# A change to a kernel

A Trainium2 kernel in raw Bass. Each change is traced through the code before it is run; then its result is given, and at the end why.

## The inputs

The reference program's inputs, by name, type and shape:

~~~text
x: float32 [4, 1024, 512]
cond_2048: float32 [4, 1024]
cond_1024: float32 [4, 512]
L0_cond_norm1_g: float32 [512]
L0_cond_norm1_b: float32 [512]
L0_cond_norm2_g: float32 [512]
L0_cond_norm2_b: float32 [512]
L0_cond_Wx: float32 [1024, 512]
L0_cond_bx: float32 [1024]
L0_cond_Wz: float32 [1024, 512]
L0_cond_bz: float32 [1024]
L0_cond_Wf: float32 [512, 1024]
L0_cond_bf: float32 [512]
L0_cond_Wada: float32 [1536, 1024]
L0_cond_bada: float32 [1536]
L0_cond_Wc1: float32 [1024, 1024]
L0_cond_bc1: float32 [1024]
L0_cond_Wc2: float32 [1024, 1024]
L0_cond_bc2: float32 [1024]
L0_cond_Wdbc1: float32 [96, 1024]
L0_cond_Wdt1: float32 [1024, 64]
L0_cond_bdt1: float32 [1024]
L0_cond_Alog1: float32 [1024, 16]
L0_cond_Dp1: float32 [1024]
L0_cond_Wdbc2: float32 [96, 1024]
L0_cond_Wdt2: float32 [1024, 64]
L0_cond_bdt2: float32 [1024]
L0_cond_Alog2: float32 [1024, 16]
L0_cond_Dp2: float32 [1024]
~~~

## The kernel

This version passes the check below. Parts that the changes do not touch are left out, as marked.

~~~python
import math
import concourse.bass as bass
from concourse import mybir
from contextlib import ExitStack
fp32 = mybir.dt.float32
ALU = mybir.AluOpType
ACT = mybir.ActivationFunctionType
B, S, D, E, N, R = 4, 1024, 512, 1024, 16, 64
P = 128
TC = 512
NC = B * S // TC
DT = D // P
ET = E // P
KE = E // P
TB = TC // P
RD = R + 2 * N
# ... lines 17 to 19 left out
NU = 2 * B * ET
def setup_kernel(nc, t, scratch):
    with ExitStack() as ctx:
        def sb(name, shape):
            return ctx.enter_context(nc.sbuf_tensor(name, shape, fp32))
        def sem(name):
            return ctx.enter_context(nc.semaphore(name))
# ... lines 27 to 29 left out
        wz = sb("wz", [P, KE, D])
# ... lines 31 to 54 left out
        ps = [ctx.enter_context(nc.psum_tensor(f"ps{i}", [P, TC], fp32)) for i in range(8)]
# ... lines 56 to 82 left out
        def _(sp):
# ... lines 84 to 113 left out
            for f in range(NF):
# ... lines 115 to 119 left out
                if f in (1, 2):
                    half = slice((f - 1) * KE // 2, f * KE // 2)
# ... lines 122 to 142 left out
        def _(pool):
# ... lines 144 to 153 left out
            with pool.Fori(0, NC // 2) as b:
                for k in range(2):
# ... lines 156 to 162 left out
                    for j in range(TB):
                        last = nc.gpsimd.tensor_tensor(xsk[:, j, :], xin[:, k, j, :], bfb[:], ALU.add)
# ... lines 165 to 223 left out
        def _(dve):
# ... lines 225 to 243 left out
            nc.vector.tensor_tensor(rows[:, 6, :], ps[7][0:B, :], rows[:, 6, :], ALU.add).then_inc(row_step, 1)
            dve.wait_ge(gs_in, 16)
            def normalise(c, b, k):
                for half in range(2):
                    for j in range(TB):
                        if half == 0 and j == 0:
                            dve.wait_ge(x_in[k], 16 * (b + 1))
                        if half == 1:
                            dve.wait_ge(x1_ready, TB * c + j + 1)
                        nc.vector.bn_stats(st[:, j, :], xin[:, k, j, :]).then_inc(stats_step, 1)
                    dve.wait_ge(stats_step, 16 * c + 8 * half + TB)
# ... lines 255 to 257 left out
                    dve.wait_ge(stats_step, 16 * c + 8 * half + 8)
                    nc.vector.tensor_scalar(ve[:], mv[:, :, 1], EPS, None, ALU.add).then_inc(ve_ready, 1)
                    if half == 0:
                        for j in range(TB):
                            nc.vector.scalar_tensor_tensor(out=xin[:, k, j, :], in0=xin[:, k, j, :], scalar=mv[:, j, 0:1],
                                                           in1=gain[:], op0=ALU.subtract, op1=ALU.mult).then_inc(n1_ready, 1)
                        dve.wait_ge(rs_ready, 2 * c + 1)
                        for j in range(TB):
                            dve.wait_ge(n1_ready, TB * c + j + 1)
                            nc.vector.scalar_tensor_tensor(out=xin[:, k, j, :], in0=xin[:, k, j, :], scalar=rs[:, j:j + 1],
                                                           in1=shift[:], op0=ALU.mult, op1=ALU.add).then_inc(x1_ready, 1)
                    else:
                        dve.wait_ge(rs_ready, 2 * c + 2)
                        for j in range(TB):
                            nc.vector.tensor_scalar(xn2[:, bass.ds(TB * c + j, 1), :], xin[:, k, j, :], mv[:, j, 0:1],
                                                    rs[:, j:j + 1], ALU.subtract, ALU.mult).then_inc(n2_ready, 1)
            with dve.Fori(0, NC // 2) as b:
# ... lines 275 to 280 left out
            nc.vector.tensor_copy(wproj[:, 1].rearrange("p a r -> p (a r)"), ps[6][:, 0:DT * RD]).then_inc(proj_ready[1], 1)
            nc.vector.tensor_copy(dbias[:, 1:2], ps[6][0:RD, DT * RD:DT * RD + 1]).then_inc(proj_ready[1], 1)
            dve.wait_ge(proj_ready[1], 2)
            dve.wait_ge(bcz_ready, NF)
            nc.vector.tensor_scalar(par[:, 0, :, PBX], par[:, 0, :, PBX], -LOW, None, ALU.add).then_inc(par_ready, 1)
            nc.vector.tensor_tensor(par[:, :, :, PZD], par[:, :, :, PBZ], par[:, :, :, PDP],
                                    ALU.mult).then_inc(par_ready, 1)
            for c in range(NC):
# ... lines 289 to 291 left out
                nc.vector.tensor_scalar(dbo[:, 1, :], ps[c % 2][0:RD, :], dbias[:, 1:2], None,
                                        ALU.add).then_inc(dbo_ready[1], 1)
        @block.tensor
        def _(pe):
            def modulate():
                pe.wait_ge(silu_ready, 1)
                pe.wait_ge(wada_in, 32)
                for m in range(2):
                    for k in range(KE):
                        last = nc.tensor.matmul(ps[6 + m][0:B, :], ct[:, k * B:(k + 1) * B], wada[:, k, m * D:(m + 1) * D],
                                                start=(k == 0), stop=(k == KE - 1))
                    last.then_inc(ada_mm, 1)
                pe.wait_ge(row_step, 1)
                for k in range(KE):
                    last = nc.tensor.matmul(ps[7][0:B, :], ct[:, k * B:(k + 1) * B], wada[:, k, 2 * D:3 * D],
                                            start=(k == 0), stop=(k == KE - 1))
                last.then_inc(ada_mm, 1)
            def transposed(f):
# ... lines 310 to 313 left out
                for k in range(DT):
                    last = nc.tensor.matmul(ps[2 + f % 2][:, k * P:(k + 1) * P], wcz[:, f % 2, k * P:(k + 1) * P],
                                            ident[:], start=True, stop=True, is_transpose=True)
                for k in range(DT):
# ... lines 318 to 321 left out
                last = nc.tensor.matmul(ps[5 + d][0:RD, DT * RD:DT * RD + 1], wdbc[:, d, e, :],
                                        par[:, d, e, PBZ:PBZ + 1], start=False, stop=(e == ET - 1),
                                        skip_group_check=True)
                last.then_inc(wczt_mm, 1)
            def transpose_tokens(c, d):
                pe.wait_ge(n2_ready, TB * (c + 1))
                if c + d > 0:
                    pe.wait_ge(xnt_ready, DT * c + d)
                for j in range(TB):
                    last = nc.tensor.matmul(ps[7][:, j * P:(j + 1) * P], xn2[:, TB * c + j, d * P:(d + 1) * P],
                                            ident[:], start=True, stop=True, is_transpose=True)
                last.then_inc(xnt_mm, 1)
            def project(d, c, bank):
                for k in range(DT):
                    last = nc.tensor.matmul(bank[0:RD, :], wproj[:, d, k, :], xn_tile(c, k),
                                            start=(k == 0), stop=(k == DT - 1))
                last.then_inc(dbc_mm[d], 1)
            pe.wait_ge(wz_in, 16)
            pe.wait_ge(id_ready, 2)
            for f in range(NF + 1):
# ... lines 342 to 347 left out
                for k in range(KE):
                    if f < NF:
                        last = nc.tensor.matmul(ps[f % 2][:], wct[:, f % 2, k, :], wz[:, k, :],
                                                start=(k == 0), stop=(k == KE - 1))
                        if k == KE - 1:
                            last.then_inc(fold_mm, 1)
# ... lines 354 to 361 left out
                if f < NF:
                    for k in range(KE):
                        last = nc.tensor.matmul(ps[4][:, f:f + 1], wct[:, f % 2, k, :], bz[:, k:k + 1],
                                                start=(k == 0), stop=(k == KE - 1), skip_group_check=True)
                    last.then_inc(bias_mm, 1)
                if f >= FX:
                    c = f - FX
                    pe.wait_ge(proj_ready[0], 2)
                    pe.wait_ge(xnt_ready, DT * (c + 1))
                    if c >= 1:
                        pe.wait_ge(dbo_ready[0], c)
                    project(0, c, ps[5])
            pe.wait_ge(wcz_ready, NF)
            pe.wait_ge(proj_ready[1], 2)
            for c in range(NC):
                if c >= 2:
                    pe.wait_ge(dbo_ready[1], c - 1)
                project(1, c, ps[c % 2])
# ... lines 380 to 383 left out
HR = 4
DR = 3
BR = 3
# ... lines 387 to 389 left out
def before(kinds, q):
    return sum(KINDS.count(x) * (q // N) + KINDS[:q % N].count(x) for x in kinds)
POOLED = [q for q in range(NU * N) if kind(q) != "A"]
TURNED = [q for q in range(NU * N) if kind(q) == "A"]
def inflow_step(i):
    return max(POOLED[i - DR] + 1, POOLED[i] // N * N - 2)
INFLOWS_AT = {q: [i for i in range(DR, len(POOLED)) if inflow_step(i) == q] for q in range(NU * N)}
def ssm_kernel(nc, t, scratch):
    with ExitStack() as ctx:
        def sb(name, shape):
            return ctx.enter_context(nc.sbuf_tensor(name, shape, fp32))
        def sem(name):
            return ctx.enter_context(nc.semaphore(name))
        ident, par = t["ident"], t["par_sb"]
        cres = sb("cres", [P, N, S])
        bst = sb("bst", [P, BR, S])
        dbu = sb("dbu", [P, DR, S])
        hbuf = sb("hbuf", [P, HR, S])
        xn = sb("xn", [P, 2, DT, TC])
        dl = sb("dl", [KD, S])
        delta, du = (sb(n, [P, 2, S]) for n in ("delta", "du"))
        soft, ud, yrd, silu, ybuf, dec, dut = (sb(n, [P, S]) for n in (
            "soft", "ud", "yrd", "silu", "ybuf", "dec", "dut"))
        abuf = sb("abuf", [P, 2, S])
        bt = sb("bt", [P, 2, ET, N])
        wf = sb("wf", [P, ET, D])
        wz = sb("wzs", [P, 2, D])
        wdt = sb("wdt", [KD, 2, P])
        wx = sb("wx", [P, D])
        skip, xres, gateb = (sb(n, [P, D]) for n in ("skip", "xres", "gateb"))
        y = ctx.enter_context(nc.psum_tensor("y", [P, S], fp32))
        slot = [ctx.enter_context(nc.psum_tensor(f"slot{i}", [P, S], fp32)) for i in range(2)]
# ... lines 422 to 428 stand in the diff
        turned, bt_mm, dut_mm, scaled, bt_ready, dut_ready = (sem(n) for n in (
            "turned", "bt_mm", "dut_mm", "scaled", "bt_ready", "dut_ready"))
        ones_ready, dps_mm, z_mm, mx_mm, ytr_mm, ud_mm, summed, proj_mm = (sem(n) for n in (
            "ones_ready", "dps_mm", "z_mm", "mx_mm", "ytr_mm", "ud_mm", "summed", "proj_mm"))
        soft_step, soft_ready, ud_ready, decay_ready, y_read, sig_step, sig_ready = (sem(n) for n in (
            "soft_step", "soft_ready", "ud_ready", "decay_ready", "y_read", "sig_step", "sig_ready"))
        delta_ready, du_ready, scanned, dve_prod, silu_ready, gated, proj_read = (sem(n) for n in (
            "delta_ready", "du_ready", "scanned", "dve_prod", "silu_ready", "gated", "proj_read"))
        pool_b, pool_prod, res_step, out_ready = (sem(n) for n in ("pool_b", "pool_prod", "res_step", "out_ready"))
        block = ctx.enter_context(nc.Block())
        TAIL = (B - 1) * ET
# ... lines 440 to 443 left out
        def pair(k):
            return k // (2 * ET) * ET + k % ET
        def half(h):
            return slice(h * TC, (h + 1) * TC)
# ... lines 448 to 455 left out
        def projection_of(k):
            return (k // (2 * ET) - 1) * ET + k % ET if gates(k) and k >= 2 * ET else None
        def wait_scanned_out(eng, q):
            if kind(q) == "V":
                eng.wait_ge(dve_prod, before("V", q + 1))
            else:
                eng.wait_ge(scanned, q + 1)
        def wait_product(eng, q):
            if kind(q) == "V":
                eng.wait_ge(dve_prod, before("V", q + 1))
# ... lines 466 to 485 stand in the diff
                sp.dma_start(wz[:, k % 2, :], scratch["wz"][wtile(k)]).then_inc(unit_in[k % 2], 16)
                sp.dma_start(wdt[:, k % 2, :], t["wdtT"][wtile(k)]).then_inc(unit_in[k % 2], 16)
            def load_dl(g):
                for h in range(2):
                    sp.dma_start(dl[0:R, half(h)], scratch["dl"][g % 2, g // 2 * 2 + h]).then_inc(dl_in, 16)
                sp.dma_start(dl[R:R + N, :], scratch["bc"][g % 2, g // 2, 0:N, :]).then_inc(dl_in, 16)
            def load_tokens(b, h):
                sp.dma_start(xn[:, h], scratch["xn"][2 * b + h]).then_inc(xn_in[h], 16)
            def load_b(i):
                q = POOLED[i]
                g = q // SEQ
                sp.dma_start(bst[:, i % BR, :],
                             scratch["bc"][g % 2, g // 2, q % N, :].partition_broadcast(P)).then_inc(b_in[i % BR], 16)
            def load_c(g, n):
                sp.dma_start(cres[:, n, :],
                             scratch["bc"][g % 2, g // 2, N + n, :].partition_broadcast(P)).then_inc(c_in[n], 16)
# ... lines 502 to 517 stand in the diff
            def load_gated(i, landed):
                sp.dma_start(yp_tile(i), scratch["yg"][i // ET].rearrange("e p t -> p e t")[
                    :, :, i % ET * P:(i % ET + 1) * P]).then_inc(landed, 16)
            def store_gated(k):
                sp.wait_ge(gated, 2 * pair(k) + 2)
                sp.dma_start(scratch["yg"][k // (2 * ET), k % ET], ybuf[:]).then_inc(yg_out, 16)
# ... lines 524 to 529 stand in the diff
            for h in range(2):
# ... lines 531 to 541 stand in the diff
                block_before = projection_of(k - 1) if k > 0 else None
                for c in range(N):
                    q = N * k + c
                    if kind(q) != "A" and before("VP", q) + BR < len(POOLED):
# ... lines 546 to 551 stand in the diff
                    if c == 0 and backward(k) and e == ET - 1 and k + 1 < NU:
                        for h in range(2):
                            sp.wait_ge(z_mm, 2 * k + h + 1)
# ... lines 555 to 562 stand in the diff
                        sp.dma_start(wx[:], t["wxT"][e]).then_inc(wx_in, 16)
                    if c == 5 and k > 0 and not backward(k - 1):
                        sp.wait_ge(y_read, k)
                        sp.dma_start(scratch["yf"][pair(k - 1)], yrd[:]).then_inc(y_out, 16)
                    if c == 5 and k > 0 and has_mx(k - 1) and not backward(k - 1):
                        sp.wait_ge(silu_ready, 2 * mx_index(k - 1) + 2)
                        sp.dma_start(scratch["si"][pair(k - 1)], silu[:]).then_inc(si_out, 16)
                    if c == 6 and e == ET - 2 and k + 2 < NU:
                        sp.wait_ge(dps_mm, 2 * (k + 2))
                        load_dl((k + 2) // ET)
                    if c == 6 and block_before is not None:
                        store_result(block_before)
                    if c == 10 and gates(k):
                        store_gated(k - 1)
                        if backward(k):
                            sp.wait_ge(si_out, 16 * (ET - 1) * (b + 1))
                            sp.dma_start(silu[:], scratch["si"][pair(k)]).then_inc(si_in, 16)
# ... lines 580 to 590 stand in the diff
                        wait_product(sp, q - 5)
                        load_c(k // ET + 1, c - 5)
# ... lines 593 to 616 stand in the diff
            def delta_product(k):
                pe.wait_ge(unit_in[k % 2], 32 * (k // 2 + 1))
                pe.wait_ge(dl_in, 48 * (k // ET + 1))
                for h in range(2):
                    if k >= 2 and has_mx(k - 2):
                        pe.wait_ge(silu_ready, 2 * mx_index(k - 2) + h + 1)
                    elif k >= 2 and h == 0 and projection_of(k - 2) is not None:
                        pe.wait_ge(proj_read, projection_of(k - 2) + 1)
                    elif k >= 1:
                        pe.wait_ge(dut_ready, 2 * k - 1 + h)
                    nc.tensor.matmul(mb[h][:], wdt[:, k % 2, :], dl[:, half(h)], start=True, stop=True).then_inc(dps_mm, 1)
            def z_part(k, h, ks):
                if 0 in ks:
                    pe.wait_ge(xn_in[h], 16 * (k // (2 * ET) + 1))
                    if k > 0 and gates(k - 1):
                        pe.wait_ge(gated, 2 * pair(k - 2) + h + 1)
                    else:
                        pe.wait_ge(delta_ready, 2 * k + h + 1)
                for i in ks:
                    last = nc.tensor.matmul(mb[h][:], wz[:, k % 2, i * P:(i + 1) * P], xn[:, h, i, :],
                                            start=(i == 0), stop=(i == DT - 1))
                if DT - 1 in ks:
                    last.then_inc(z_mm, 1)
            def mx_part(k, h, ks):
                if 0 in ks:
                    pe.wait_ge(wx_in, 16 * (mx_index(k) + 1))
                    pe.wait_ge(dut_ready, 2 * (k + 1) + h + 1)
                for i in ks:
                    last = nc.tensor.matmul(mb[h][:], wx[:, i * P:(i + 1) * P], xn[:, h, i, :],
                                            start=(i == 0), stop=(i == DT - 1))
                if DT - 1 in ks:
                    last.then_inc(mx_mm, 1)
            def skip_terms(k):
                pe.wait_ge(ud_ready, 2 * k + 2)
                if k > 0:
                    pe.wait_ge(y_read, k)
                for j in range(ET):
                    last = nc.tensor.matmul(y[:, j * P:(j + 1) * P], ud[:, j * P:(j + 1) * P], ident[:],
                                            start=(j % TB == 0), stop=False, is_transpose=True, skip_group_check=True)
                last.then_inc(ud_mm, 1)
            def sum_chunk(q):
                wait_product(pe, q)
                for j in range(ET):
                    last = nc.tensor.matmul(y[:, j * P:(j + 1) * P], hbuf[:, q % HR, j * P:(j + 1) * P], ident[:],
                                            start=False, stop=(q % N == N - 1), is_transpose=True,
                                            skip_group_check=True)
                last.then_inc(summed, 1)
            def turn_inflow(q):
                a = before("A", q)
                pe.wait_ge(scaled, 2 * (a + 1))
                wait_scanned_out(pe, q - 2)
                for j in range(ET):
                    last = nc.tensor.matmul(slot[q % 2][:, j * P:(j + 1) * P], abuf[:, a % 2, j * P:(j + 1) * P],
                                            ident[:], start=True, stop=True, is_transpose=True)
                last.then_inc(turned, 1)
            def turn_b(g):
                pe.wait_ge(du_ready, 2 * ET * g + 1)
                pe.wait_ge(dl_in, 48 * (g + 1))
                for j in range(ET):
                    last = nc.tensor.matmul(mb[0][:, j * N:(j + 1) * N], dl[R:R + N, j * P:(j + 1) * P],
                                            ident[R:R + N, R:R + N], start=True, stop=True, is_transpose=True)
                last.then_inc(bt_mm, 1)
            def turn_du(k, h):
                pe.wait_ge(du_ready, 2 * k + h + 1)
                if h == 0 and k % ET == 0:
                    pe.wait_ge(bt_ready, k // ET + 1)
                for j in range(TB):
                    last = nc.tensor.matmul(mb[h][:, j * P:(j + 1) * P],
                                            du[:, k % 2, (TB * h + j) * P:(TB * h + j + 1) * P], ident[:],
                                            start=True, stop=True, is_transpose=True)
                last.then_inc(dut_mm, 1)
# ... lines 688 to 708 stand in the diff
            def project(i, bank, es):
                if 0 in es:
                    wait_loaded(pe, i)
                    pe.wait_ge(wf_in, 16)
                for e in es:
# ... lines 714 to 725 stand in the diff
                z_part(0, h, range(DT))
            turn_b(0)
            for h in range(2):
                turn_du(0, h)
            for k in range(NU):
                e, zs = k % ET, z_step(k)
                new_b = (k + 1) % ET == 0
                for c in range(N):
                    q = N * k + c
                    if kind(q) == "A":
                        turn_inflow(q)
                    if c == 3:
                        if k + 1 < NU:
# ... lines 739 to 742 left out
                    if c == 0 and k > 0 and has_mx(k - 1):
                        mx_part(k - 1, 1, range(2, DT))
                    if c == 0 and k > 0 and projection_of(k - 1) is not None:
                        project(projection_of(k - 1), mb[0], range(ET // 2, ET))
                    if c == 7 and gates(k):
                        transpose_y(k - 1)
                    if k + 1 < NU:
                        if zs <= c < zs + 4:
                            z_part(k + 1, (c - zs) // 2, range((c - zs) % 2 * 2, (c - zs) % 2 * 2 + 2))
                        if c == zs + 4 and new_b:
                            turn_b((k + 1) // ET)
                        if c == (zs + 5 if new_b else zs + 4):
                            turn_du(k + 1, 0)
                        if c == zs + 6:
# ... lines 757 to 774 stand in the diff
            def softplus_start(k):
                if k > 0:
                    act.wait_ge(delta_ready, 2 * k)
                if k >= 2 and has_mx(k - 2):
                    act.wait_ge(silu_ready, 2 * mx_index(k - 2) + 2)
                for h in range(2):
                    act.wait_ge(dps_mm, 2 * k + h + 1)
                    nc.scalar.activation(soft[:, half(h)], mb[h][:], ACT.Abs).then_inc(soft_step, 1)
                act.wait_ge(soft_step, 3 * k + 2)
                nc.scalar.activation(soft[:], soft[:], ACT.Exp, scale=-1.0).then_inc(soft_step, 1)
            def softplus_end(k):
                act.wait_ge(soft_step, 3 * k + 3)
                nc.scalar.activation(soft[:], soft[:], ACT.Ln, bias=1.0).then_inc(soft_ready, 1)
            def skip_half(k, h):
                f = wtile(k)
                act.wait_ge(z_mm, 2 * k + h + 1)
                if k > 0:
                    act.wait_ge(ud_mm, k)
                nc.scalar.activation(ud[:, half(h)], mb[h][:], ACT.Identity, scale=par[:, f // ET, f % ET, PDP:PDP + 1],
                                     bias=par[:, f // ET, f % ET, PZD:PZD + 1]).then_inc(ud_ready, 1)
            def sigmoid_half(k, h):
                i = 2 * mx_index(k) + h
                act.wait_ge(mx_mm, i + 1)
                nc.scalar.activation(soft[:, half(h)], mb[h][:], ACT.Relu,
                                     bias=par[:, 0, k % ET, PBX:PBX + 1]).then_inc(sig_step, 1)
                act.wait_ge(sig_step, 3 * i + 1)
                nc.scalar.activation(soft[:, half(h)], soft[:, half(h)], ACT.Exp, scale=-1.0).then_inc(sig_step, 1)
                act.wait_ge(sig_step, 3 * i + 2)
                nc.scalar.activation(soft[:, half(h)], soft[:, half(h)], ACT.Ln, scale=math.exp(-LOW),
                                     bias=1.0).then_inc(sig_step, 1)
                act.wait_ge(sig_step, 3 * i + 3)
                nc.scalar.activation(soft[:, half(h)], soft[:, half(h)], ACT.Exp, scale=-1.0).then_inc(sig_ready, 1)
            def copy_y(k):
                act.wait_ge(summed, N * (k + 1))
                if k > 0 and backward(k - 1):
                    act.wait_ge(ytr_mm, 2 * pair(k - 1) + 2)
                elif k > 0:
                    act.wait_ge(y_out, 16 * (pair(k - 1) + 1))
                nc.scalar.activation(yrd[:], y[:], ACT.Copy).then_inc(y_read, 1)
            def scale_half(q, h):
                a, g, n = before("A", q), q // SEQ, q % N
                act.wait_ge(dut_ready, 2 * (q // N) + h + 1)
# ... lines 817 to 819 left out
                for j in range(TB * h, TB * h + TB):
                    last = nc.scalar.activation(abuf[:, a % 2, j * P:(j + 1) * P], dut[:, j * P:(j + 1) * P],
                                                ACT.Copy, scale=bt[:, g % 2, j, n:n + 1])
                last.then_inc(scaled, 1)
            def copy_bt(g):
                act.wait_ge(bt_mm, g + 1)
                nc.scalar.activation(bt[:, g % 2].rearrange("p e n -> p (e n)"), mb[0][:, 0:ET * N],
                                     ACT.Copy).then_inc(bt_ready, 1)
            def copy_dut(k, h):
                act.wait_ge(dut_mm, 2 * k + h + 1)
                if k > 0:
                    act.wait_ge(scaled, len(SCALE_STEPS) * k - 1 + h)
                nc.scalar.activation(dut[:, half(h)], mb[h][:], ACT.Copy).then_inc(dut_ready, 1)
# ... lines 833 to 839 left out
            for k in range(NU):
                f, zs = wtile(k), z_step(k)
                new_b = (k + 1) % ET == 0
                for c in range(N):
# ... lines 844 to 846 left out
                    if kind(q) == "A":
                        if before("A", q) > 0:
                            act.wait_ge(scanned, TURNED[before("A", q) - 1] + 1)
                        decays = dec[:]
                    else:
                        if q >= 2:
                            wait_scanned_out(act, q - 2)
                        decays = slot[q % 2][:]
                    nc.scalar.activation(decays, delta[:, k % 2, :], ACT.Exp,
                                         scale=par[:, f // ET, f % ET, PA + c:PA + c + 1]).then_inc(decay_ready, 1)
# ... lines 857 to 862 left out
                    if k + 1 < NU:
# ... lines 864 to 877 left out
            copy_y(NU - 1)
        @block.gpsimd
        def _(pool):
            nc.gpsimd.memset(dl[R:KD, :], 1.0).then_inc(ones_ready, 1)
            def inflow(i):
                q = POOLED[i]
                k = q // N
                pool.wait_ge(b_in[i % BR], 16 * (i // BR + 1))
                pool.wait_ge(du_ready, 2 * k + 2)
                if i >= DR:
                    pool.wait_ge(scanned, POOLED[i - DR] + 1)
                nc.gpsimd.tensor_tensor(dbu[:, i % DR, :], bst[:, i % BR, :], du[:, k % 2, :], ALU.mult).then_inc(pool_b, 1)
            def product(q):
                pool.wait_ge(c_in[q % N], 16 * (q // SEQ + 1))
                pool.wait_ge(scanned, q + 1)
                nc.gpsimd.tensor_tensor(hbuf[:, q % HR, :], hbuf[:, q % HR, :], cres[:, q % N, :],
                                        ALU.mult).then_inc(pool_prod, 1)
            def finish_result(i):
                pool.wait_ge(proj_read, i + 1)
                pool.wait_ge(gate_in, 16 * (i // ET + 1))
                nc.gpsimd.tensor_tensor(skip_tile(i), skip_tile(i), gateb[:], ALU.mult).then_inc(res_step, 1)
                pool.wait_ge(res_step, i + 1)
                wait_loaded(pool, i)
                nc.gpsimd.tensor_tensor(skip_tile(i), skip_tile(i), x_tile(i), ALU.add).then_inc(out_ready, 1)
            for i in range(DR):
                inflow(i)
            for k in range(NU):
                for c in range(N):
                    q = N * k + c
                    if q >= 1 and kind(q - 1) != "V":
                        product(q - 1)
                    for i in INFLOWS_AT[q]:
# ... lines 910 to 919 stand in the diff
                dve.wait_ge(soft_ready, k + 1)
                if k >= 2:
                    dve.wait_ge(decay_ready, N * (k - 1))
                for h in range(2):
                    nc.vector.scalar_tensor_tensor(out=delta[:, k % 2, half(h)], in0=mb[h][:], scalar=0.0,
                                                   in1=soft[:, half(h)], op0=ALU.max, op1=ALU.add).then_inc(delta_ready, 1)
            def inflow_half(k, h):
                f = wtile(k)
                dve.wait_ge(ud_ready, 2 * k + h + 1)
                dve.wait_ge(delta_ready, 2 * k + h + 1)
                if k >= 2:
                    dve.wait_ge(pool_b, before("VP", N * (k - 1)))
                    dve.wait_ge(dut_mm, 2 * (k - 1))
                nc.vector.scalar_tensor_tensor(out=du[:, k % 2, half(h)], in0=mb[h][:],
                                               scalar=par[:, f // ET, f % ET, PBZ:PBZ + 1],
                                               in1=delta[:, k % 2, half(h)], op0=ALU.add, op1=ALU.mult).then_inc(du_ready, 1)
            def silu_half(k, h):
# ... lines 937 to 939 left out
                    if stored > 0:
                        dve.wait_ge(si_out, 16 * stored)
                nc.vector.scalar_tensor_tensor(out=silu[:, half(h)], in0=mb[h][:],
                                               scalar=par[:, 1, k % ET, PBX:PBX + 1],
                                               in1=soft[:, half(h)], op0=ALU.add, op1=ALU.mult).then_inc(silu_ready, 1)
            def gate_y(k):
                b, e = k // (2 * ET), k % ET
                if e > 0:
# ... lines 948 to 958 stand in the diff
                nc.vector.tensor_tensor(skip_tile(i), bank[:], skip_tile(i), ALU.add).then_inc(proj_read, 1)
            finish_delta(0)
            for h in range(2):
                inflow_half(0, h)
            for k in range(NU):
                zs = z_step(k)
                step = -1 if backward(k) else 1
                for c in range(N):
                    q = N * k + c
                    dve.wait_ge(decay_ready, q + 1)
                    if kind(q) == "A":
                        dve.wait_ge(turned, before("A", q + 1))
                        decays, inflows = dec, slot[q % 2]
                    else:
                        dve.wait_ge(pool_b, before("VP", q + 1))
                        decays, inflows = slot[q % 2], dbu[:, before("VP", q) % DR, :]
                    if q >= HR:
                        dve.wait_ge(summed, q - HR + 1)
                    h = slot[q % 2] if kind(q) == "V" else hbuf[:, q % HR, :]
                    nc.vector.tensor_tensor_scan(h[:, ::step], decays[:, ::step], inflows[:, ::step], 0.0,
                                                 ALU.mult, ALU.add).then_inc(scanned, 1)
                    if kind(q) == "V":
                        dve.wait_ge(scanned, q + 1)
                        dve.wait_ge(c_in[c], 16 * (q // SEQ + 1))
                        nc.vector.tensor_tensor(hbuf[:, q % HR, :], slot[q % 2][:], cres[:, c, :],
                                                ALU.mult).then_inc(dve_prod, 1)
                    if c == 1 and k > 0:
                        if has_mx(k - 1):
                            silu_half(k - 1, 1)
                        if projection_of(k - 1) is not None:
# ... lines 989 to 1004 stand in the diff
            "gs": nc.dram_tensor("gs_s", (B, 2, D), fp32).ap(),
            "gate": nc.dram_tensor("gate_s", (B, D), fp32).ap(),
            "wz": nc.dram_tensor("wz_s", (2 * ET, P, D), fp32).ap(),
            "xn": nc.dram_tensor("xn_s", (NC, P, DT, TC), fp32).ap(),
            "dl": nc.dram_tensor("dl_s", (2, NC, R, TC), fp32).ap(),
            "bc": nc.dram_tensor("bc_s", (2, B, 2 * N, S), fp32).ap(),
            "xs": nc.dram_tensor("xs_s", (NC, P, TB, D), fp32).ap(),
            "yf": nc.dram_tensor("yf_s", (B * ET, P, S), fp32).ap(),
            "si": nc.dram_tensor("si_s", (B * ET, P, S), fp32).ap(),
            "yg": nc.dram_tensor("yg_s", (B, ET, P, S), fp32).ap(),
        }
        t["ident"] = ctx.enter_context(nc.sbuf_tensor("ident", [P, P], fp32))
        t["par_sb"] = ctx.enter_context(nc.sbuf_tensor("par", [P, 2, ET, NP_], fp32))
        setup_kernel(nc, t, scratch)
        ssm_kernel(nc, t, scratch)
def kernel(**inputs):
# ... lines 1021 to 1027 left out
    xc = x.reshape(NC, TB, P, D).transpose(0, 2, 1, 3)
# ... lines 1029 to 1032 left out
    arrays = {
        "x": np.concatenate([xc, xc[:2]]),
        "cT": tiles(a["cond_2048"].T).reshape(P, KE * B),
        "wadaT": tiles(a["Wada"].T),
        "g1": a["norm1_g"], "b1": a["norm1_b"], "bada": a["bada"], "bf": a["bf"],
        "g2": a["norm2_g"].reshape(DT, P).T, "b2": a["norm2_b"].reshape(DT, P).T,
# ... lines 1039 to 1045 left out
        "wxT": a["Wx"].reshape(ET, P, DT, P).transpose(0, 3, 2, 1).reshape(ET, P, D),
        "wfT": a["Wf"].T.reshape(ET, P, D),
# ... lines 1048 to 1055 left out
    t["out"] = nc.dram_tensor("out_t", (NC, P, TB, D), fp32, kind="ExternalOutput").ap()
    build(nc, t)
    got = run_bass_kernel_spmd(nc, [feed], core_ids=[0])
    return np.ascontiguousarray(got.results[0]["out_t"].transpose(0, 2, 1, 3).reshape(B, S, D))
~~~

## The check

Each version is built for the chip and then run in the instruction-level simulator with its race detector on. The run must end, and the outputs must be finite and agree with the reference within bounds. A version can fail by a data race, a semaphore race, a deadlock, NaN or inf, wrong values, a read of memory that it has not written, or a refusal by the build. The simulator fills memory that was never written with NaN and refuses most reads of bytes that still belong to an earlier tile.

## Change 1, to the kernel above

~~~diff
--- before.py
+++ after.py
@@ -422,7 +422,10 @@
         mb = [ctx.enter_context(nc.psum_tensor(f"mb{i}", [P, TC], fp32)) for i in range(2)]
         b_in = [sem(f"b_in{i}") for i in range(BR)]
         c_in = [sem(f"c_in{n}") for n in range(N)]
-        unit_in, xn_in, tail_in = ([sem(f"{n}{j}") for j in range(2)] for n in ("unit_in", "xn_in", "tail_in"))
+        unit_in, xn_in = ([sem(f"{n}{j}") for j in range(2)] for n in ("unit_in", "xn_in"))
+        last_in = sem("last_in")
+        rest_in, early_in, tile6_in, rest_step, rest_ready, tail_step, tail_ready = (sem(n) for n in (
+            "rest_in", "early_in", "tile6_in", "rest_step", "rest_ready", "tail_step", "tail_ready"))
         dl_in, wx_in, wf_in, yf_in, yp_in, gate_in, si_in = (sem(n) for n in (
             "dl_in", "wx_in", "wf_in", "yf_in", "yp_in", "gate_in", "si_in"))
         y_out, yg_out, out_out, si_out = (sem(n) for n in ("y_out", "yg_out", "out_out", "si_out"))
@@ -466,20 +469,31 @@
             else:
                 eng.wait_ge(pool_prod, before("PA", q + 1))
         def yp_tile(i):
-            if i > TAIL and (i - TAIL) % 2 == 1:
-                return dbu[:, 0, :].rearrange("p (e t) -> p e t", e=ET)
-            return ybuf[:].rearrange("p (e t) -> p e t", e=ET)
-        def yf_tile(k):
-            return ybuf[:] if k < NU - 1 else xn[:, 1, 0:2, :].rearrange("p a t -> p (a t)")
+            return (ybuf if i < TAIL - 1 else soft)[:].rearrange("p (e t) -> p e t", e=ET)
+        def gated_tile(e):
+            if e < DT:
+                return xn[:, e // 2, e % 2 * 2:e % 2 * 2 + 2, :].rearrange("p a t -> p (a t)")
+            return (delta[:, 0, :], du[:, 0, :], ud[:], ybuf[:])[e - DT]
         def skip_tile(i):
-            return skip[:] if i < TAIL else xn[:, 0, i % 2, :]
+            if i == TAIL - 1:
+                return wz[:, 0, :]
+            return skip[:] if i < TAIL else cres[:, i - TAIL, 0:D]
         def x_tile(i):
-            return xres[:] if i < TAIL else xn[:, 0, 2 + i % 2, :]
+            if i == TAIL - 1:
+                return wx[:]
+            return xres[:] if i < TAIL else cres[:, i - TAIL, D:2 * D]
+        def tail_bank(i):
+            j = i - TAIL
+            if j in (2, 3):
+                return slot[1][:, half(j - 2)]
+            if j in (4, 5):
+                return y[:, half(j - 4)]
+            return mb[j % 2][:]
         def wait_loaded(eng, i):
-            if i < TAIL:
+            if i == TAIL - 1:
+                eng.wait_ge(last_in, 48)
+            else:
                 eng.wait_ge(yp_in, 48 * (i + 1))
-            else:
-                eng.wait_ge(tail_in[i % 2], 48 * ((i - TAIL) // 2 + 1))
         @block.sync
         def _(sp):
             def load_weights(k):
@@ -502,16 +516,14 @@
             def load_gate(b):
                 sp.dma_start(gateb[:], scratch["gate"][b].partition_broadcast(P)).then_inc(gate_in, 16)
             def load_forward_y(k):
-                if k == NU - 1:
-                    sp.wait_ge(z_mm, 2 * k + 2)
-                elif projection_of(k) is not None:
+                if k < NU - 1 and projection_of(k) is not None:
                     sp.wait_ge(proj_mm, projection_of(k) + 1)
-                elif k >= 2 * ET:
+                elif 2 * ET <= k < NU - 1:
                     sp.wait_ge(proj_mm, projection_of(k - ET) + 1)
                 if pair(k) > 0:
                     sp.wait_ge(yg_out, 16 * pair(k))
                 sp.wait_ge(y_out, 16 * (pair(k) + 1))
-                sp.dma_start(yf_tile(k), scratch["yf"][pair(k)]).then_inc(yf_in, 16)
+                sp.dma_start(ybuf[:], scratch["yf"][pair(k)]).then_inc(yf_in, 16)
             def load_outcome(i, landed):
                 sp.dma_start(skip_tile(i), scratch["xs"][i // TB, :, i % TB, :]).then_inc(landed, 16)
                 sp.dma_start(x_tile(i), t["x"][i // TB, :, i % TB, :]).then_inc(landed, 16)
@@ -524,6 +536,10 @@
             def store_result(i):
                 sp.wait_ge(out_ready, i + 1)
                 sp.dma_start(t["out"][i // TB, :, i % TB, :], skip_tile(i)).then_inc(out_out, 16)
+            def load_last_gated(e):
+                k = NU - ET + e
+                sp.wait_ge(yg_out, 16 * (pair(k) + 1))
+                sp.dma_start(gated_tile(e), scratch["yg"][B - 1, e]).then_inc(early_in if e < ET - 2 else tile6_in, 16)
             load_weights(0)
             sp.wait_ge(ones_ready, 1)
             load_dl(0)
@@ -531,11 +547,8 @@
                 load_tokens(0, h)
             for i in range(BR):
                 load_b(i)
-            for n in range(N):
-                load_c(0, n)
+                load_c(0, i)
             load_weights(1)
-            sp.dma_start(wf[:], t["wfT"].rearrange("e p d -> p e d")).then_inc(wf_in, 16)
-            load_gate(0)
             for k in range(NU):
                 b, e = k // (2 * ET), k % ET
                 block_now = projection_of(k)
@@ -546,6 +559,11 @@
                         i = before("VP", q)
                         sp.wait_ge(pool_b, i + 1)
                         load_b(i + BR)
+                    if k == 0 and c + BR < N:
+                        load_c(0, c + BR)
+                    if k == ET and c == 0:
+                        sp.dma_start(wf[:], t["wfT"].rearrange("e p d -> p e d")).then_inc(wf_in, 16)
+                        load_gate(0)
                     if c == 0 and k + 2 < NU:
                         sp.wait_ge(z_mm, 2 * k + 2)
                         load_weights(k + 2)
@@ -555,8 +573,26 @@
                             load_tokens(b + 1, h)
                     if c == 3 and gates(k):
                         load_forward_y(k - 1)
-                    if c == 12 and k == NU - 1:
+                    if k == NU - 1 and c == 0:
+                        sp.wait_ge(z_mm, 2 * k + 2)
+                        sp.wait_ge(mx_mm, 2 * B * ET)
+                        load_outcome(block_now, last_in)
+                        load_gated(block_now, last_in)
+                        sp.wait_ge(decay_ready, N * k)
+                        sp.wait_ge(pool_b, before("VP", N * k))
+                        sp.wait_ge(dut_mm, 2 * k)
+                        for tile in range(ET - 2):
+                            load_last_gated(tile)
+                    if k == NU - 1 and c == 12:
+                        store_result(block_now)
+                        load_gate(B - 1)
+                        sp.wait_ge(ud_mm, NU)
+                        load_last_gated(ET - 2)
                         load_forward_y(k)
+                    if k == NU - 1 and c >= ET:
+                        wait_product(sp, q - ET)
+                        sp.dma_start(skip_tile(TAIL + c - ET), scratch["xs"][NC - 2 + (c - ET) // TB, :, c % TB, :]).then_inc(rest_in, 16)
+                        sp.dma_start(x_tile(TAIL + c - ET), t["x"][NC - 2 + (c - ET) // TB, :, c % TB, :]).then_inc(rest_in, 16)
                     if c == 3 and has_mx(k):
                         if mx_index(k) > 0:
                             sp.wait_ge(mx_mm, 2 * mx_index(k))
@@ -580,11 +616,11 @@
                     if c == 10 and k % (2 * ET) == 0 and k > 2 * ET:
                         sp.wait_ge(out_ready, ET * (b - 1))
                         load_gate(b - 1)
-                    if c == 11 and block_now is not None:
+                    if c == 11 and block_now is not None and k < NU - 1:
                         if block_now > 0:
                             sp.wait_ge(out_out, 16 * block_now)
                         load_outcome(block_now, yp_in)
-                    if c == 13 and block_now is not None:
+                    if c == 13 and block_now is not None and k < NU - 1:
                         sp.wait_ge(yg_out, 16 * (pair(k - 1) + 1))
                         load_gated(block_now, yp_in)
                     if e == ET - 1 and k + 1 < NU and c >= 5:
@@ -593,24 +629,12 @@
                     if e == 0 and k >= ET and c < 5:
                         wait_product(sp, q - 5)
                         load_c(k // ET, N - 5 + c)
-            store_result(TAIL - 1)
-            load_gate(B - 1)
-            store_gated(NU - 1)
             for i in range(TAIL, B * ET):
-                if i > TAIL + 1:
-                    sp.wait_ge(out_out, 16 * (i - 1))
-                    sp.wait_ge(out_ready, i - 1)
-                load_outcome(i, tail_in[i % 2])
-                if i > TAIL + 1:
-                    sp.wait_ge(proj_mm, i - 1)
-                sp.wait_ge(yg_out, 16 * B * ET)
-                load_gated(i, tail_in[i % 2])
-                if i > TAIL:
-                    store_result(i - 1)
-            store_result(B * ET - 1)
+                sp.wait_ge(tail_ready, i - TAIL + 1)
+                sp.dma_start(t["out"][i // TB, :, i % TB, :], x_tile(i)).then_inc(out_out, 16)
             sp.wait_ge(out_out, 16 * B * ET)
             sp.wait_ge(y_out, 16 * B * ET)
-            sp.wait_ge(yg_out, 16 * B * ET)
+            sp.wait_ge(yg_out, 16 * (B * ET - 1))
             sp.wait_ge(si_out, 16 * B * (ET - 1))
         @block.tensor
         def _(pe):
@@ -688,21 +712,21 @@
             def transpose_y(k):
                 pe.wait_ge(y_read, k + 1)
                 pe.wait_ge(yf_in, 16 * (pair(k) + 1))
-                yf = yf_tile(k)
                 for h in range(2):
                     if k + 2 < NU:
                         pe.wait_ge(delta_ready, 2 * (k + 2) + h + 1)
-                    elif h == 0:
+                    elif k == NU - 2 and h == 0:
                         pe.wait_ge(proj_read, projection_of(k) + 1)
                     elif k == NU - 2:
-                        pe.wait_ge(dut_ready, 2 * (k + 1) + 2)
+                        pe.wait_ge(proj_read, projection_of(k + 1) + 1)
                     else:
-                        pe.wait_ge(gated, 2 * pair(k - 1) + 2)
+                        pe.wait_ge(scanned, NU * N - 1)
+                    bank = mb[h] if k < NU - 1 else slot[0][:, half(h)]
                     for j in range(TB):
-                        nc.tensor.matmul(mb[h][:, j * P:(j + 1) * P], yrd[:, (TB * h + j) * P:(TB * h + j + 1) * P],
+                        nc.tensor.matmul(bank[:, j * P:(j + 1) * P], yrd[:, (TB * h + j) * P:(TB * h + j + 1) * P],
                                          ident[:], start=(j == 0), stop=False, is_transpose=True, skip_group_check=True)
                     for j in range(TB):
-                        last = nc.tensor.matmul(mb[h][:, j * P:(j + 1) * P], yf[:, (TB * h + j) * P:(TB * h + j + 1) * P],
+                        last = nc.tensor.matmul(bank[:, j * P:(j + 1) * P], ybuf[:, (TB * h + j) * P:(TB * h + j + 1) * P],
                                                 ident[:], start=False, stop=(j == TB - 1), is_transpose=True,
                                                 skip_group_check=True)
                     last.then_inc(ytr_mm, 1)
@@ -714,12 +738,28 @@
                     last = nc.tensor.matmul(bank[:], yp_tile(i)[:, e, :], wf[:, e, :], start=(e == 0), stop=(e == ET - 1))
                 if ET - 1 in es:
                     last.then_inc(proj_mm, 1)
-            def start_projection(k):
-                if k + 1 < NU:
-                    pe.wait_ge(dut_ready, 2 * (k + 1) + 1)
-                else:
-                    pe.wait_ge(gated, 2 * pair(k - 1) + 1)
-                project(projection_of(k), mb[0], range(0, ET // 2))
+            def project_last(i, es):
+                j = i - TAIL
+                if 0 in es:
+                    pe.wait_ge(early_in, 16 * (ET - 2))
+                    if j < 2:
+                        pe.wait_ge(gated, 2 * pair(NU - 2) + j + 1)
+                    elif j < 4:
+                        pe.wait_ge(dve_prod, before("V", NU * N))
+                        pe.wait_ge(scanned, NU * N)
+                    elif j < 6:
+                        pe.wait_ge(y_read, NU)
+                    else:
+                        pe.wait_ge(proj_read, i - 5)
+                if ET - 2 in es:
+                    pe.wait_ge(tile6_in, 16)
+                if ET - 1 in es:
+                    pe.wait_ge(gated, 2 * B * ET)
+                for e in es:
+                    last = nc.tensor.matmul(tail_bank(i), gated_tile(e)[:, j * P:(j + 1) * P], wf[:, e, :],
+                                            start=(e == 0), stop=(e == ET - 1))
+                if ET - 1 in es:
+                    last.then_inc(proj_mm, 1)
             pe.wait_ge(ones_ready, 1)
             delta_product(0)
             for h in range(2):
@@ -757,18 +797,28 @@
                             turn_du(k + 1, 1)
                     if has_mx(k) and c >= 13:
                         mx_part(k, (c - 13) // 2, range((c - 13) % 2 * 2, (c - 13) % 2 * 2 + 2))
-                    if c == 15 and projection_of(k) is not None:
-                        start_projection(k)
+                    if c == 15 and projection_of(k) is not None and k + 1 < NU:
+                        pe.wait_ge(dut_ready, 2 * (k + 1) + 1)
+                        project(projection_of(k), mb[0], range(0, ET // 2))
+                    if k == NU - 1 and c == 1:
+                        pe.wait_ge(dut_ready, 2 * NU)
+                    if k == NU - 1 and 1 <= c <= 4:
+                        project(projection_of(k), mb[1], range(2 * (c - 1), 2 * c))
+                    if k == NU - 1 and 9 <= c <= 14:
+                        for i in range(TAIL, TAIL + 2):
+                            project_last(i, (c - 9,))
+                    if k == NU - 1 and c == 15:
+                        for i in range(TAIL, TAIL + 2):
+                            project_last(i, (ET - 2,))
             for q in range(NU * N - 3, NU * N):
                 sum_chunk(q)
-            project(projection_of(NU - 1), mb[0], range(ET // 2, ET))
+            project_last(TAIL + 2, range(ET - 1))
             transpose_y(NU - 1)
-            for i in range(TAIL, B * ET):
-                if i - TAIL < 2:
-                    pe.wait_ge(gated, 2 * B * ET)
-                else:
-                    pe.wait_ge(proj_read, i - 1)
-                project(i, mb[i % 2], range(ET))
+            project_last(TAIL + 3, range(ET - 1))
+            for i in range(TAIL, TAIL + 4):
+                project_last(i, (ET - 1,))
+            for i in range(TAIL + 4, B * ET):
+                project_last(i, range(ET))
         @block.scalar
         def _(act):
             nc.scalar.preload_act_table_set("natural_log_exp_and_others")
@@ -910,10 +960,16 @@
                         inflow(i)
                     if c == 3 and k > 0 and projection_of(k - 1) is not None:
                         finish_result(projection_of(k - 1))
+                    if c == 7 and k == NU - 1:
+                        finish_result(projection_of(k))
             if kind(N - 1) != "V":
                 product(NU * N - 1)
-            for i in range(TAIL - 1, B * ET):
-                finish_result(i)
+            pool.wait_ge(gate_in, 16 * B)
+            pool.wait_ge(rest_in, 32 * ET)
+            for i in range(TAIL, B * ET):
+                nc.gpsimd.tensor_tensor(skip_tile(i), skip_tile(i), gateb[:], ALU.mult).then_inc(rest_step, 1)
+                pool.wait_ge(rest_step, i - TAIL + 1)
+                nc.gpsimd.tensor_tensor(skip_tile(i), skip_tile(i), x_tile(i), ALU.add).then_inc(rest_ready, 1)
         @block.vector
         def _(dve):
             def finish_delta(k):
@@ -948,11 +1004,10 @@
                     dve.wait_ge(si_in, 16 * ((ET - 1) * b + e))
                 else:
                     dve.wait_ge(silu_ready, 2 * mx_index(k) + 2)
-                if k == NU - 1:
-                    dve.wait_ge(proj_mm, projection_of(k) + 1)
                 for h in range(2):
+                    bank = mb[h][:] if k < NU - 1 else slot[0][:, half(h)]
                     dve.wait_ge(ytr_mm, 2 * pair(k) + h + 1)
-                    nc.vector.tensor_tensor(ybuf[:, half(h)], mb[h][:], silu[:, half(h)], ALU.mult).then_inc(gated, 1)
+                    nc.vector.tensor_tensor(ybuf[:, half(h)], bank, silu[:, half(h)], ALU.mult).then_inc(gated, 1)
             def read_projection(i, bank):
                 dve.wait_ge(proj_mm, i + 1)
                 wait_loaded(dve, i)
@@ -989,16 +1044,21 @@
                             read_projection(projection_of(k - 1), mb[0])
                     if c == 5 and k + 1 < NU:
                         finish_delta(k + 1)
+                    if c == 5 and k == NU - 1:
+                        read_projection(projection_of(k), mb[1])
                     if c == 7 and gates(k):
                         gate_y(k - 1)
                     if c in (zs + 2, zs + 4) and k + 1 < NU:
                         inflow_half(k + 1, (c - zs - 2) // 2)
                     if c == 15 and has_mx(k):
                         silu_half(k, 0)
-            read_projection(TAIL - 1, mb[0])
             gate_y(NU - 1)
             for i in range(TAIL, B * ET):
-                read_projection(i, mb[i % 2])
+                dve.wait_ge(proj_mm, i + 1)
+                dve.wait_ge(rest_ready, i - TAIL + 1)
+                nc.vector.tensor_tensor(x_tile(i), tail_bank(i), gateb[:], ALU.mult).then_inc(proj_read, 1)
+                dve.wait_ge(proj_read, i + 1)
+                nc.vector.tensor_tensor(x_tile(i), x_tile(i), skip_tile(i), ALU.add).then_inc(tail_ready, 1)
 def build(nc, t):
     with ExitStack() as ctx:
         scratch = {
~~~

### Trace

1. Hunks in order.
- Semaphores: `tail_in` goes; `last_in` and seven names arrive.
- Helpers: `yp_tile`, `gated_tile`, `skip_tile`, `x_tile`, `tail_bank` and `wait_loaded` move tail data into soft, xn, delta, du, ud, ybuf, wz, wx, cres, and banks slot[1], y, mb.
- Sync: `load_forward_y` always targets ybuf; `load_last_gated` is new; C rows 3..15, wf and gate 0 load later; unit 63 gains loads at c = 0, 12 and 8..15; the c = 11 and 13 loads skip unit 63; the tail is rewritten.
- Tensor: `transpose_y(63)` uses slot[0]; block 23 is projected in mb[1]; `project_last` covers 24..31.
- Pool and vector: block 23 finishes inside unit 63; tail arithmetic is split between them.

2. Constants: NU = 64, TAIL = 24, B*ET = 32, pair(56..63) = 24..31, projection_of(62) = 22, projection_of(63) = 23. `KINDS`, `gates`, `has_mx` and `backward` are left out; their uses fit gates(k) meaning that unit k-1 is backward. The 28 `si` stores, plus the direct silu branch for e = 0, fit 32 mx units, the last being unit 56.

3. Could late C rows starve unit 0? Rows 0..2 load first; step c issues row c+3 after at most `pool_b` for q = c. That inflow needs the scan of an entry at or before c-3 and, in pool order, a product of at most c-3, whose row was issued by step c-6. The wait `z_mm` 2 at c = 0 is met by the prologue's `z_part(0)`. Rows 3..15 come from c = 0..12, each once. wf and gate 0 arrive at unit 8; first project is at unit 16, with `wf_in` and `gate_in` waits intact. No cycle.

4. Block 23 loads at unit 63, c = 0. Is soft free? `transpose_y(61)` in unit 62 waits `delta_ready` 128, the last soft reads; then `ytr_mm`, `gated`, `z_part(63)`, `z_mm` 128, on which sync waits. wz[:,0] was last read by z_part(62), covered too; wx by `mx_mm` 64. Source yg[2] needs `yg_out` 384; unit 62's `load_forward_y(61)` already waited 16*29 = 464. `last_in` receives 2+1 DMAs, 48, exactly the wait.

5. Early gated tiles 0..5. xn is released by `z_mm` 128 and `mx_mm` 64. delta[:,0] belongs to unit 62: `decay_ready` 1008 covers the exponentials. du[:,0]: `pool_b` before("VP",1008) and `dut_mm` 126 cover its pool and tensor readers. No later unit writes either slot. Tile 5 needs `yg_out` 480, and store_gated(61) was issued in unit 62, c = 10. Does waiting for unit 62's end block something unit 62 needs? Its B rows were issued BR ahead, its C rows in unit 56 at latest, and block 22's loads in unit 62 at c = 11 and 13. No unit 62 work needs a unit 63 load. `early_in` totals 96, as waited.

6. mb[1] for block 23: tensor waits `dut_ready` 128 at c = 1, so copy_dut(63,1) has read mb[1]. Pairs e = 0..7 run at c = 1..4, while block 22 ends in mb[0] at c = 0. Vector reads mb[0] at c = 1, mb[1] at c = 5. `transpose_y(62)` waits `proj_read` 23 for h = 0 and 24 for h = 1. Can tensor at c = 7 block the vector engine at c = 5? That scan, q = 1013, needs `summed` 1010, chunk 1009. The exact loop placement of `sum_chunk` is left out, but the trailing loop over the last three implies a lag of three, so chunk 1009 precedes c = 7. No cycle. Pool's `finish_result(23)` at c = 7 follows product(1014), which itself needs scans after the c = 5 read; gate 2 makes `gate_in` 48.

7. Sync at c = 12: store_result(23) needs `out_ready` 24, from pool at c = 7. Gate 3 then overwrites gateb after its last reader. ud is free at `ud_mm` 64. Tile 6 needs `yg_out` 496; store_gated(62) was issued at c = 10. `load_forward_y(63)` also waits 496, so ybuf's store has finished reading. Tensor's c = 15 wait on `tile6_in` depends on none of its own later work. Closed.

8. cres reuse. At c = 8..15 sync waits product 1008..1015, freeing row n = c-8, and writes both 512-column halves. DRAM indices are chunk 6+n//4 and c%4 = n%4, matching i//TB and i%TB. `rest_in` totals 8*32 = 256 and is waited only at that total.

9. mb for 24 and 25: e = 0 waits `gated` 61 and 62, after gate_y(62) read each bank. Six contributions run at c = 9..14, e = 6 at c = 15, e = 7 after `gated` 64. Only one accumulation group is open in either bank, so the PSUM warning in the Trainium skill about a second first matmul clearing written-bits does not apply.

10. slot[0] in `transpose_y(63)`: `scanned` 1023 alone would not cover a V product still reading slot[0] for q = 1022. But kind 14 is unseen; does another wait cover it? `sum_chunk(1022)` precedes on tensor and runs `wait_product`, meaning `dve_prod` if V. Closed whatever the kind. slot[1] waits all V products and `scanned` 1024. y waits `y_read` 64, after copy_y's read. 30 waits `proj_read` 25 and 31 waits 26, the reads of 24 and 25 in their banks. Every matmul output is at most 512 fp32, within one bank.

11. Final gating: vector reads slot[0] halves after `ytr_mm`, writes ybuf halves after their transposes, and raises `gated` to 64. The old `proj_mm` wait guarded ybuf against block 23's read; block 23 now reads soft. No vector wait stands behind `project_last`, so tensor's `gated` 64 is reachable. Tile 7 is read straight from ybuf, hence 31 yg stores and final `yg_out` 496.

12. Tail arithmetic: pool makes skip = xs*gate + x, with `rest_step` between its two operations, as consecutive pool instructions need. Vector waits `rest_ready` before overwriting x_tile with proj*gate, waits `proj_read`, then adds skip. This equals (proj + xs)*gate + x. Gate 3 reaches vector through pool's `gate_in` 64. Each multiply has one PSUM input; pool has none. Output stores wait `tail_ready`; `out_out` totals 24+8 = 32 stores. An unused `tail_step` does no harm; the semaphore net is +6, about 74 in this kernel; no memory is added.

13. Every reused buffer has a wait covering its last reader, and the counts agree. The riskiest new access is `transpose_y(63)` into slot[0], whose own wait is thin; `wait_product(pe, q)` in `sum_chunk(1022)` closes it. Remaining doubt lies in lines left out, such as `has_mx`. The forecast is that the version passes.

Verdict before the run: it passes the check (chance of passing: 88 in 100).

### Result

The version passed the check. It also gave the right result on a Trainium2 chip.

## Why change 1 passed

A near version failed with a semaphore race:

~~~text
SemaphoreRace: SP (I-3957) increments semaphore 180:yp_in from 1104 to 1120 and is not ordered after PE (I-20613)'s wait for it >= 1104, which can be met by SP (I-3945) (incremented it to 1072), SP (I-3946) (incremented it to 1088), SP (I-3950) (incremented it to 1104) and also by SP (I-3946) (incremented it to 1088), SP (I-3950) (incremented it to 1104) and this update: on hardware the wait may pass after either.
~~~

From that version to this one:

~~~diff
--- before.py
+++ after.py
@@ -424,4 +424,5 @@
         c_in = [sem(f"c_in{n}") for n in range(N)]
         unit_in, xn_in = ([sem(f"{n}{j}") for j in range(2)] for n in ("unit_in", "xn_in"))
+        last_in = sem("last_in")
         rest_in, early_in, tile6_in, rest_step, rest_ready, tail_step, tail_ready = (sem(n) for n in (
             "rest_in", "early_in", "tile6_in", "rest_step", "rest_ready", "tail_step", "tail_ready"))
@@ -490,5 +491,8 @@
             return mb[j % 2][:]
         def wait_loaded(eng, i):
-            eng.wait_ge(yp_in, 48 * (i + 1))
+            if i == TAIL - 1:
+                eng.wait_ge(last_in, 48)
+            else:
+                eng.wait_ge(yp_in, 48 * (i + 1))
         @block.sync
         def _(sp):
@@ -573,6 +577,6 @@
                         sp.wait_ge(z_mm, 2 * k + 2)
                         sp.wait_ge(mx_mm, 2 * B * ET)
-                        load_outcome(block_now, yp_in)
-                        load_gated(block_now, yp_in)
+                        load_outcome(block_now, last_in)
+                        load_gated(block_now, last_in)
                         sp.wait_ge(decay_ready, N * k)
                         sp.wait_ge(pool_b, before("VP", N * k))
@@ -797,4 +801,6 @@
                         pe.wait_ge(dut_ready, 2 * (k + 1) + 1)
                         project(projection_of(k), mb[0], range(0, ET // 2))
+                    if k == NU - 1 and c == 1:
+                        pe.wait_ge(dut_ready, 2 * NU)
                     if k == NU - 1 and 1 <= c <= 4:
                         project(projection_of(k), mb[1], range(2 * (c - 1), 2 * c))
~~~

The easiest place to break was moving block 23's loads from c = 11 and 13 of unit 63 to c = 0. Previously `sp.wait_ge(out_out, 16 * block_now)` stood before them. Result 22 is stored only after its projection, so this ordered the first new increment after the tensor engine's wait for block 22.

At c = 0, sync waits for `z_mm` 128 and `mx_mm` 64. The tensor engine raises both before `project(22)` at c = 15 of unit 62 waits `yp_in` >= 48 * 23 = 1104. They therefore do not show that this wait has passed, nor that the three loads of block 22 which it counts have landed.

In the near version `load_outcome(block_now, yp_in)` could take `yp_in` from 1104 to 1120 in that window. This is the message's pair: I-3957 against the wait of I-20613. The rule behind the message is that an increment which a wait did not count must be ordered after that wait or after the increments that the wait counted; here it was ordered after neither. The Trainium skill's DMA page gives the hardware reason: with two DMAs in flight on one semaphore, completions of the later one can fill the count.

Here `last_in` receives all three loads, and `eng.wait_ge(last_in, 48)` needs all of them. `yp_in` ends at 1104, and units before 63 keep the old ordering.

The near diff also adds `pe.wait_ge(dut_ready, 2 * NU)` for `mb[1]`; the message does not test that wait.

The trace in hindsight. The forecast was right. Step 4 came nearest: it counted `last_in` at 48, but did not ask why block 23 needed its own semaphore, which was the real risk. Step 13 named slot[0] in `transpose_y(63)` as the riskiest access, and the near run does not bear on it. One sentence of step 11 is false as written: vector's `ytr_mm` wait for `transpose_y(63)` does stand behind `project_last` calls in the tensor engine's order. Its conclusion holds, because those earlier calls stop before e = ET - 1, the only contribution that waits for `gated` 64. Steps 2 and 4 rested on inferred `gates` and `has_mx`, and step 6 on an inferred `sum_chunk` lag. The pass settles these doubts for the checker: the lag's deadlock question, the reuse of soft, cres, slot[0] and `mb[1]`. The correct run on a chip agrees with it. The near version ran without the `dut_ready` wait, but its message names only `yp_in`, so whether `mb[1]` would have raced is not shown.

To carry over. When a load is issued earlier on a counting DMA semaphore, check that its first increment is still ordered after every engine's wait for the previous count, or after the increments that such a wait counts. If the wait that gave this order is dropped, look for a separate semaphore.
